# A change to a kernel

A Trainium2 kernel in raw Bass. Each change is traced through the code before it is run; then its result is given, and at the end why.

## The inputs

The reference program's inputs, by name, type and shape:

~~~text
L0_attn_hidden_states: float32 [2, 512, 512]
L0_attn_in_proj_w: float32 [18560, 512]
L0_attn_conv_w: float32 [10240, 1, 4]
L0_attn_conv_b: float32 [10240]
L0_attn_dt_bias: float32 [128]
L0_attn_A_log: float32 [128]
L0_attn_D: float32 [128]
L0_attn_norm_weight: float32 [8192]
L0_attn_out_proj_w: float32 [512, 8192]
L0_ffn_W: float32 [512, 512]
L0_ffn_b: float32 [512]
L0_ffn_A: float32 [64, 512]
L0_ffn_B: float32 [512, 64]
L0_ffn_gate_w: float32 [4, 512]
L0_ffn_gate_b: float32 [4]
~~~

## The kernel

This version passes the check below. Parts that the changes do not touch are left out, as marked.

~~~python
from contextlib import ExitStack
import numpy as np
import concourse.bass as bass
from concourse import mybir
F32 = mybir.dt.float32
F32R = mybir.dt.float32r
ALU = mybir.AluOpType
ACT = mybir.ActivationFunctionType
AXX = mybir.AxisListType.X
P = 128
NB, L, HID = 2, 512, 512
HEADS, HD, STATE, GROUPS, TAPS = 128, 64, 128, 8, 4
INTER = HEADS * HD
GN = GROUPS * STATE
KT = HID // P
NJ = L // P
STEPS = INTER // P
PER_GROUP = STEPS // GROUPS
EPS = 1e-5
RANKS = (8, 16, 32, 64)
MAXR = RANKS[-1]
NR = len(RANKS)
AG = MAXR + NR
# ... lines 24 to 43 stand in the diff
    with ExitStack() as ctx:
        def sb(name, shape, dt=F32):
            return ctx.enter_context(nc.sbuf_tensor(name, shape, dt))
        def sem(name):
            return ctx.enter_context(nc.semaphore(name))
        cs_dram = nc.dram_tensor("cs_rows", [NB, HEADS, L], F32, kind="Internal").ap()
        ident = sb("ident", [P, P])
# ... lines 51 to 55 left out
        w_b_sb = sb("w_b_sb", [MAXR, HID])
        b_row = sb("b_row", [P, HID])
        bg_row = sb("bg_row", [P, NR])
        minus_half = sb("minus_half", [P, NJ])
        xTh = sb("xTh", [P, KT, L], F32R)
        xTl = sb("xTl", [P, KT, L], F32R)
# ... lines 62 to 67 stand in the diff
        raw_o = sb("raw_o", [P, 2, HID])
        wn = sb("wn", [P, HID])
        woh = sb("woh", [P, 2, HID], F32R)
        wol = sb("wol", [P, 2, HID], F32R)
        cs_row = sb("cs_row", [P, 2, 2, L])
        mt = sb("mt", [P, 2, 2, TRIW])
        st = sb("st", [P, 2, 2, NJ, 2])
        stp = sb("stp", [P, 2, NPAR])
        hb = sb("hb", [P, 2, L + TAPS - 1])
        cv = sb("cv", [P, 2, L])
        th = sb("th", [P, 2, L])
# ... lines 79 to 85 left out
        xl = sb("xl", [P, 2, L], F32R)
        sq = sb("sq", [P, 2, L])
# ... lines 88 to 97 stand in the diff
        stats = sb("stats", [P, NJ, 6])
        mv = sb("mv", [P, NJ, 2])
        ve = sb("ve", [P, NJ])
        rstd = sb("rstd", [P, NJ])
        ag = sb("ag", [P, NJ, AG])
        sc = sb("sc", [P, NJ, NR])
        smax = sb("smax", [P, NJ])
        eq = sb("eq", [P, NJ, NR])
# ... lines 106 to 108 left out
        pr = sb("pr", [P, NJ, NR])
        psel = sb("psel", [P, NJ])
# ... lines 111 to 119 stand in the diff
            return ctx.enter_context(nc.psum_tensor(name, [P, L], F32))
        bo = [bank(f"bo{j}") for j in range(NJ)]
        bh, bg, bt, by = bank("bh"), bank("bg"), bank("bt"), bank("by")
# ... lines 123 to 125 left out
        ld_x, ld_pw = sem("ld_x"), sem("ld_pw")
        ld_raw = [sem(f"ld_raw{i}") for i in range(2)]
        ld_rawo = [sem(f"ld_rawo{i}") for i in range(2)]
        ld_cs = [sem(f"ld_cs{i}") for i in range(2)]
        st_cs, st_out = sem("st_cs"), sem("st_out")
        pv, pa, pp, pe_ = sem("pro_dve"), sem("pro_act"), sem("pro_pool"), sem("pro_pe")
        a_hev, a_th, a_tg, a_ex, a_xh, a_sq, a_wh, a_g = (sem(n) for n in (
# ... lines 133 to 140 stand in the diff
            return n * per + (CR + (per if k is None else k))
        def landed(n, u):
            return n * 8 + (16 - 8 * u)
        def apart(eng):
            eng.sem_inc(waited, 1)
        def start(eng, sems):
# ... lines 147 to 182 stand in the diff
            sp.dma_start(b_row[:, :], b_ffn.unsqueeze(0).broadcast_to([P, HID])).then_inc(ld_const, 16)
            sp.dma_start(bg_row[:, :], b_gate.unsqueeze(0).broadcast_to([P, NR])).then_inc(ld_const, 16)
            def load_pair(b, n, par_, src):
                sp.wait_ge(p_wl, did(b * LOADS + (n - 2)))
                sp.dma_start(raw[:, par_, :], src).then_inc(ld_raw[par_], 16)
# ... lines 188 to 194 stand in the diff
                    sp.wait_ge(p_wol, did(b * STEPS + (m - 2)))
                    sp.dma_start(raw_o[:, u, :],
# ... lines 197 to 209 stand in the diff
                sp.dma_start(raw_o[:, 0, :], w_dt).then_inc(ld_pw, 16)
                sp.dma_start(raw_o[:, 1, 0:KT * AG], w_ag).then_inc(ld_pw, 16)
                groups(sp, b, group_slot)
                sp.wait_ge(pv, b * PRO_DVE + PRO_DVE_CS)
                sp.dma_start(cs_dram[bass.ds(b, 1)].rearrange("a h l -> h (a l)"), csT).then_inc(st_cs, 16)
# ... lines 215 to 221 stand in the diff
        @block.scalar
        def _(act):
# ... lines 224 to 226 left out
            def split_hi(b, n, u):
                act.wait_ge(ld_raw[u], landed(b * LOADS + n, u))
                act.activation(wh[:, u, :], raw[:, u, :], ACT.Copy).then_inc(a_wh, 1)
            def evacuate(b, un, u, src):
                act.wait_ge(v_tap, did(b * UNITS + (un - 2), 3))
                act.activation(hb[:, u, TAPS - 1:], src[:, :], ACT.Copy).then_inc(a_hev, 1)
            def tanh_conv(b, un, u):
                act.wait_ge(v_tap, did(b * UNITS + un, 3))
# ... lines 235 to 240 stand in the diff
                    act.wait_ge(t_c, did(b * GROUPS + g))
                    evacuate(b, g * 2 + 1, 1, bg)
                if 1 <= at:
                    act.wait_ge(t_gm, did(b * GROUPS + (g - 1)))
                    for j in range(NJ - 1):
                        e = act.activation(gt[:, bass.ds(g - 1, 1), OFF[j] + P:OFF[j] + TRI[j]]
                                           .rearrange("p a c -> p (a c)"),
                                           bo[j][:, P:TRI[j]], ACT.Copy, scale=0.25)
                    e.then_inc(a_g, 1)
# ... lines 250 to 270 stand in the diff
                    act.wait_ge(t_out, did(b * STEPS + (m - 3)))
                    act.activation(xh[:, 1 - u, :], xg[:, 1 - u, :], ACT.Copy).then_inc(a_xh, 1)
                if has(at, 0):
                    act.wait_ge(t_g, did(b * STEPS + m))
                    act.wait_ge(v_sg, did(b * STEPS + (m - 1)))
                    act.activation(tg[:, :], bg[:, :], ACT.Tanh, scale=0.5).then_inc(a_tg, 1)
                if has(at, -1):
                    act.wait_ge(p_sqa, did(b * STEPS + (m - 3)))
                    act.activation(sq[:, 1 - u, :], xg[:, 1 - u, :], ACT.Square).then_inc(a_sq, 1)
                if has(at, 2):
                    if at >= 0:
                        act.wait_ge(t_g, did(b * STEPS + m))
# ... lines 283 to 290 stand in the diff
                e.then_inc(pa, 1)
# ... lines 292 to 300 stand in the diff
                act.activation(ex[:, :, :], sc[:, :, :], ACT.Exp).then_inc(pa, 1)
                groups(act, b, group_slot)
                slots(act, b, slot, no_end)
        @block.gpsimd
        def _(pool):
# ... lines 306 to 319 left out
            def split_lo(b, n, u):
                pool.wait_ge(a_wh, did(b * LOADS + n))
                pool.tensor_tensor(wl[:, u, :], raw[:, u, :], wh[:, u, :].bitcast(F32), ALU.subtract)\
                    .then_inc(p_wl, 1)
# ... lines 324 to 328 left out
            def first_tap(b, un, u):
                pool.wait_ge(a_hev, did(b * UNITS + un))
                pool.wait_ge(v_h2, did(b * UNITS + (un - 2)))
                pool.wait_ge(p_stp, did(b * UNITS + un))
                apart(pool)
# ... lines 334 to 347 stand in the diff
                    pool.wait_ge(ld_rawo[1 - u], landed(b * STEPS + (m - 1), 1 - u))
                    pool.wait_ge(p_wol, did(b * STEPS + (m - 2)))
# ... lines 350 to 364 left out
                if has(at, -1):
                    pool.wait_ge(a_xh, did(b * STEPS + (m - 1)))
                    pool.tensor_tensor(xl[:, 1 - u, :], xg[:, 1 - u, :], xh[:, 1 - u, :].bitcast(F32),
                                       ALU.subtract).then_inc(p_xl, 1)
# ... lines 369 to 413 stand in the diff
            pe.wait_ge(const_ok, CONST)
            def three(dst, lhs, rhs, stop=True):
                pairs = [(lhs[a], rhs[c]) for a, c in ((0, 0), (0, 1), (1, 0))]
                for n, (a, c) in enumerate(pairs):
                    for k in range(KT):
                        mm = pe.matmul(dst, a(k), c(k), start=(n == 0 and k == 0),
                                       stop=(stop and n == 2 and k == KT - 1))
                return mm
            def weights(w, u, kind):
                return lambda k: w[:, u, (kind * KT + k) * P:(kind * KT + k + 1) * P]
            def tokens(t, j=None):
                return lambda k: t[:, k, :] if j is None else t[:, k, P * j:P * (j + 1)]
            def project(dst, u, kind):
                return three(dst[:, :], (weights(wh, u, kind), weights(wl, u, kind)), (tokens(xTh), tokens(xTl)))
            def group_slot(b, g, u, at):
                if 0 <= at < GROUPS:
                    pe.wait_ge(p_wl, did(b * LOADS + g))
# ... lines 431 to 441 stand in the diff
                    pe.wait_ge(v_g, did(b * GROUPS + (g - 2)))
                    for j in range(NJ):
# ... lines 444 to 450 stand in the diff
                    pe.wait_ge(a_hev, did(b * UNITS + (m + (2 * GROUPS - 1))))
                    project(bh, u, 0).then_inc(t_hs, 1)
                if has(at, -1):
# ... lines 454 to 460 stand in the diff
                                           mt[:, v, h, OFF[j]:OFF[j] + TRI[j]], start=(j == 0),
                                           stop=(j == NJ - 1))
                    mm.then_inc(t_y, 1)
                if has(at, 0):
                    if at == 0:
                        pe.wait_ge(a_hev, did(b * UNITS + (2 * GROUPS - 1)))
                    pe.wait_ge(v_sg, did(b * STEPS + (m - 1)))
                    project(bg, u, 1).then_inc(t_g, 1)
# ... lines 469 to 479 stand in the diff
                    mm.then_inc(t_out, 1)
                if has(at, 0):
                    pe.wait_ge(v_h2, did(b * UNITS + (m + 2 * GROUPS)))
                    pe.wait_ge(v_x, did(b * STEPS + (m - 1)))
                    for j in range(NJ):
                        mm = pe.transpose(bt[:, P * j:P * (j + 1)], h2[:, u, P * j:P * (j + 1)], ident[:, :])
                    mm.then_inc(t_t, 1)
            def group_end(b, g, more):
                pe.wait_ge(p_sqa, did(g * PER_GROUP + (PER_GROUP - 1)))
                pe.wait_ge(v_y1, did(g * PER_GROUP + (PER_GROUP - 1 + more)))
                for j in range(NJ):
# ... lines 491 to 536 stand in the diff
                for k in range(TAPS - 1):
                    if k:
# ... lines 539 to 545 left out
            def group_slot(b, g, u, at):
# ... lines 547 to 549 left out
                if at >= 1:
                    dve.wait_ge(a_g, did(b * GROUPS + (g - 1)))
                    for j in range(NJ):
                        i = dve.scalar_tensor_tensor(
                            out=gt[:, bass.ds(g - 1, 1), OFF[j]:OFF[j] + P].rearrange("p a c -> p (a c)"),
                            in0=bo[j][:, 0:P], scalar=0.25, in1=causal[:, :], op0=ALU.mult, op1=ALU.mult)
                    i.then_inc(v_g, 1)
# ... lines 557 to 565 stand in the diff
                dve.wait_ge(a_ex, did(b * STEPS + m, 2, h + 1))
# ... lines 567 to 584 stand in the diff
                    dve.scalar_tensor_tensor(out=y1[:, :], in0=h2[:, v, :], scalar=stp[:, v, 5:6], in1=by[:, :],
                                             op0=ALU.mult, op1=ALU.add).then_inc(v_y1, 1)
                    dve.wait_ge(v_y1, did(b * STEPS + (m - 1)))
                    dve.wait_ge(p_xl, did(b * STEPS + (m - 3)))
                    dve.wait_ge(a_sq, did(b * STEPS + (m - 3)))
                    dve.tensor_tensor(xg[:, v, :], y1[:, :], sg[:, v, :], ALU.mult).then_inc(v_xg, 1)
                if has(at, 0):
                    dve.wait_ge(t_t, did(b * STEPS + (m - 2)))
                    silu_conv(b, m + 2 * GROUPS, u)
                    dve.wait_ge(a_tg, did(b * STEPS + m))
# ... lines 595 to 617 stand in the diff
                    done[0] += 1
                    ins.then_inc(pv, 1)
# ... lines 620 to 628 stand in the diff
                    tick(dve.bn_aggr(mv[:, j, :], stats[:, j, :]))
# ... lines 630 to 638 stand in the diff
                for j in range(NJ):
                    link(dve.tensor_tensor(xTl[:, :, P * j:P * (j + 1)],
# ... lines 641 to 657 stand in the diff
                dve.wait_ge(p_st, did(b * STEPS - 1))
                link(dve.tensor_scalar(dv, bg[:, :], hp[:, 0:1], None, ALU.add))
# ... lines 660 to 665 stand in the diff
                link(dve.tensor_tensor(pr[:, :, :], ex[:, :, :], over_r(rse[:, :]), ALU.mult))
                link(dve.tensor_reduce(psel[:, :], pr[:, :, :], AXX, ALU.max))
# ... lines 668 to 688 left out
                link(dve.scalar_tensor_tensor(out=dw, in0=dh, scalar=2.0, in1=dm, op0=ALU.mult, op1=ALU.add))
                link(dve.tensor_scalar(dh, dw, nA[:, 1:2], None, ALU.mult))
# ... lines 691 to 713 stand in the diff
    import concourse.bacc as bacc
    from concourse.bass_utils import run_bass_kernel_spmd as run
    np_ = {k.split("_", 1)[1]: np.asarray(v) for k, v in inputs.items()}
    at = {k: np_[k] for k in np_}
# ... lines 718 to 752 left out
~~~

## The check

Each version is built for the chip and then run in the instruction-level simulator with its race detector on. The run must end, and the outputs must be finite and agree with the reference within bounds. A version can fail by a data race, a semaphore race, a deadlock, NaN or inf, wrong values, a read of memory that it has not written, or a refusal by the build. The simulator fills memory that was never written with NaN and refuses most reads of bytes that still belong to an earlier tile.

## Change 1, to the kernel above

~~~diff
--- before.py
+++ after.py
@@ -24,20 +24,26 @@
 TRI = [L - P * j for j in range(NJ)]
 OFF = [sum(TRI[:j]) for j in range(NJ)]
 TRIW = sum(TRI)
+ON_ACT = (0, 1)
+ON_DVE = ((OFF[0], OFF[0] + P), (OFF[1], OFF[1] + P), (OFF[2], TRIW))
 UNITS = 2 * GROUPS + STEPS
 LOADS = GROUPS + STEPS
 NPAR = 7
 SERIES = [1.0 / (2 * k + 1) for k in range(8)]
-PRO_ACT, PRO_POOL, PRO_PE = 6, 5, 6
+PRO_ACT = 6
+(POOL_RSTD, POOL_DT, POOL_AG, POOL_FFN, POOL_ACC), PRO_POOL = range(1, 6), 5
+(PE_XT, PE_DT, PE_AG, PE_FFN, PE_UT, PE_CS, PE_LORA), PRO_PE = range(1, 8), 7
 PRO_DVE_VAR = 2 * NJ + 1
 PRO_DVE_XN = PRO_DVE_VAR + NJ
 PRO_DVE_XT = PRO_DVE_XN + NJ
-PRO_DVE_SC = PRO_DVE_XT + 5
-PRO_DVE_ABS = PRO_DVE_SC + 2
-PRO_DVE_UM = PRO_DVE_ABS + 17
+PRO_DVE_ABS = PRO_DVE_XT + 2
+PRO_DVE_AG = PRO_DVE_ABS + 2
+PRO_DVE_SC = PRO_DVE_AG + 4
+PRO_DVE_UM = PRO_DVE_SC + 16
 PRO_DVE_CS = PRO_DVE_UM + 16
 PRO_DVE_UT = PRO_DVE_CS + 1
-PRO_DVE = PRO_DVE_UT + NJ + 2 * NJ
+PRO_DVE_TAB = PRO_DVE_UT + 2 * NJ
+PRO_DVE = PRO_DVE_TAB + NJ
 CONST = 10
 CR = 4
 def mixer_kernel(nc, x, w_step, w_bc, w_dt, w_out, par, headpar, w_ffn, w_ag, w_b, b_ffn, b_gate, out):
@@ -62,6 +68,7 @@
         gt = sb("gt", [P, GROUPS, TRIW])
         tab = sb("tab", [P, STEPS, 2, NJ, 2])
         acc = sb("acc", [P, NJ, HID])
+        x_all = sb("x_all", [P, NB, NJ, HID])
         raw = sb("raw", [P, 2, 2 * KT * P])
         wh = sb("wh", [P, 2, 2 * KT * P], F32R)
         wl = sb("wl", [P, 2, 2 * KT * P], F32R)
@@ -88,10 +95,8 @@
         sqa = sb("sqa", [P, L])
         ms = sb("ms", [P, NJ])
         rr = sb("rr", [P, NJ])
-        rr2 = sb("rr2", [P, NJ])
         gflat = gt[:, :, :].rearrange("p g c -> p (g c)")
-        xin = gflat[:, 0:NJ * HID].rearrange("p (j d) -> p j d", j=NJ)
-        xn = gflat[:, NJ * HID:2 * NJ * HID].rearrange("p (j d) -> p j d", j=NJ)
+        xn = gflat[:, 0:NJ * HID].rearrange("p (j d) -> p j d", j=NJ)
         raw_f = mt[:, :, :, :].rearrange("p a b c -> p (a b c)")[:, 0:KT * HID]
         whf = wh[:, :, :].rearrange("p a c -> p (a c)")
         wlf = wl[:, :, :].rearrange("p a c -> p (a c)")
@@ -111,9 +116,9 @@
         rpsel = sb("rpsel", [P, NJ])
         msk = sb("msk", [P, NR, NJ])
         seen = sb("seen", [P, NR, NJ])
-        um = sb("um", [P, NJ, MAXR])
-        uT = sb("uT", [MAXR, L])
-        dv, dm, dab, de = cv[:, 0], cv[:, 1], th[:, 0], th[:, 1]
+        um = gflat[:, GROUPS * TRIW - NJ * MAXR:].rearrange("p (j c) -> p j c", j=NJ)
+        uT = gflat[0:MAXR, GROUPS * TRIW - NJ * MAXR - L:GROUPS * TRIW - NJ * MAXR]
+        dv, dm, dab, de = (mt[:, 1, :, :].rearrange("p b c -> p (b c)")[:, L * n:L * (n + 1)] for n in range(4))
         dz, dw, dh, dden = sg[:, 0], sg[:, 1], y1[:, :], xg[:, 0]
         dtT, csT = xg[:, 1], sq[:, 0]
         def bank(name):
@@ -133,8 +138,8 @@
             "a_hev", "a_th", "a_tg", "a_ex", "a_xh", "a_sq", "a_wh", "a_g"))
         p_tap, p_wl, p_stp, p_st, p_wn, p_woh, p_wol, p_xl, p_sqa, p_zero, p_rr = (sem(n) for n in (
             "p_tap", "p_wl", "p_stp", "p_st", "p_wn", "p_woh", "p_wol", "p_xl", "p_sqa", "p_zero", "p_rr"))
-        v_tap, v_h2, v_y1, v_xg, v_sg, v_d, v_m, v_x, v_g, v_ms, v_rr, v_acc = (sem(n) for n in (
-            "v_tap", "v_h2", "v_y1", "v_xg", "v_sg", "v_d", "v_m", "v_x", "v_g", "v_ms", "v_rr", "v_acc"))
+        v_tap, v_h2, v_y1, v_xg, v_sg, v_d, v_m, v_x, v_g, v_ms, v_acc = (sem(n) for n in (
+            "v_tap", "v_h2", "v_y1", "v_xg", "v_sg", "v_d", "v_m", "v_x", "v_g", "v_ms", "v_acc"))
         t_b, t_c, t_gm, t_hs, t_g, t_t, t_y, t_out, t_ss = (sem(n) for n in (
             "t_b", "t_c", "t_gm", "t_hs", "t_g", "t_t", "t_y", "t_out", "t_ss"))
         def did(n, per=1, k=None):
@@ -147,36 +152,39 @@
             for s in sems:
                 eng.sem_inc(s, CR)
         def slots(eng, b, slot, group_end):
-            last = b * GROUPS + (GROUPS - 1)
-            for m in (-2, -1, 0, 1):
-                slot(b, m, m % 2, m, (m - 2) % PER_GROUP, b * GROUPS, False)
+            for m in range(-2, 3):
+                slot(b, m, m % 2, m, (m - 2) % PER_GROUP, m == 2, None)
             with eng.Fori(0, GROUPS - 1) as r:
-                for u in range(2):
-                    slot(b, r * PER_GROUP + (2 + u), u, 2, u, b * GROUPS + r, u == 0)
+                slot(b, r * PER_GROUP + 3, 1, 2, 1, False, None)
                 with eng.Fori(1, PER_GROUP // 2) as q:
                     for u in range(2):
-                        slot(b, r * PER_GROUP + q * 2 + (2 + u), u, 2, q * 2 + u, b * GROUPS + r, False)
+                        slot(b, r * PER_GROUP + q * 2 + (2 + u), u, 2, q * 2 + u, False, None)
                 group_end(b, b * GROUPS + r, 1)
-            for m in range(STEPS + 2 - PER_GROUP, STEPS + 2):
-                slot(b, m, m % 2, m, (m - 2) % PER_GROUP, last, m == STEPS + 2 - PER_GROUP)
-            group_end(b, last, 0)
+                slot(b, r * PER_GROUP + (2 + PER_GROUP), 0, 2, 0, True, b * GROUPS + r)
+            for m in range(STEPS + 3 - PER_GROUP, STEPS + 2):
+                slot(b, m, m % 2, m, (m - 2) % PER_GROUP, False, None)
+            group_end(b, b * GROUPS + (GROUPS - 1), 0)
         def no_end(b, g, more):
             pass
         def has(m, k):
             return 0 <= m + k < STEPS
         def groups(eng, b, slot):
-            slot(b, -1, 1, -1)
-            slot(b, 0, 0, 0)
-            with eng.Fori(0, GROUPS // 2 - 1) as q:
+            for g in (-1, 0, 1):
+                slot(b, g, g % 2, g)
+            with eng.Fori(1, GROUPS // 2 - 1) as q:
                 for u in range(2):
-                    slot(b, q * 2 + (1 + u), (1 + u) % 2, 1)
-            slot(b, GROUPS - 1, (GROUPS - 1) % 2, GROUPS - 1)
-            slot(b, GROUPS, 0, GROUPS)
+                    slot(b, q * 2 + u, u, 2)
+            for g in (GROUPS - 2, GROUPS - 1, GROUPS):
+                slot(b, g, g % 2, g)
+        def xb(b):
+            return x_all[:, bass.ds(b, 1)].rearrange("p b j d -> p (b j) d")
         def bc(ap, j=NJ, n=HD):
             return ap.unsqueeze(3).broadcast_to([P, j, 2, n])
         block = ctx.enter_context(nc.Block())
         @block.sync
         def _(sp):
+            sp.dma_start(x_all[:, :, :, :].rearrange("p b j d -> p (b j) d"),
+                         x.rearrange("b (j p) d -> p (b j) d", p=P)).then_inc(ld_x, 16)
             sp.dma_start(par_sb[:, :, :], par).then_inc(ld_const, 16)
             sp.dma_start(hp[:, :], headpar).then_inc(ld_const, 16)
             sp.dma_start(w_b_sb[:, :], w_b).then_inc(ld_const, 16)
@@ -188,7 +196,7 @@
             def group_slot(b, g, u, at):
                 if at + 1 < GROUPS:
                     load_pair(b, g + 1, (u + 1) % 2, w_bc[bass.ds(g + 1, 1)].rearrange("a p c -> p (a c)"))
-            def slot(b, m, u, at, kk, grp, first):
+            def slot(b, m, u, at, kk, first, ended):
                 if has(at, 2):
                     load_pair(b, m + (2 + GROUPS), u, w_step[bass.ds(m + 2, 1)].rearrange("a p c -> p (a c)"))
                 if has(at, 0):
@@ -197,13 +205,12 @@
                                  w_out[bass.ds(m, 1)].rearrange("a p c -> p (a c)")).then_inc(ld_rawo[u], 16)
                 if has(at, 1):
                     sp.wait_ge(v_d, did(b * STEPS + (m - 1), 2))
+                    sp.wait_ge(a_ex, did(b * STEPS + (m - 1), 2))
                     sp.dma_start(
                         cs_row[:, (u + 1) % 2, :, :].rearrange("p h l -> p (h l)"),
                         cs_dram[bass.ds(b, 1), bass.ds(m * 2 + 2, 2), :].rearrange("a h l -> a (h l)")
                         .broadcast_to([P, 2 * L])).then_inc(ld_cs[(u + 1) % 2], 16)
             with sp.Fori(0, NB) as b:
-                sp.wait_ge(v_m, did(b * STEPS - 1, 2))
-                sp.dma_start(xin, x[bass.ds(b, 1)].rearrange("a (j p) d -> p (a j) d", p=P)).then_inc(ld_x, 16)
                 sp.wait_ge(t_y, did(b * STEPS - 1))
                 sp.dma_start(raw_f, w_ffn).then_inc(ld_pw, 16)
                 sp.wait_ge(p_wol, did(b * STEPS - 1))
@@ -215,7 +222,7 @@
                 sp.wait_ge(st_cs, b * 16 + 16)
                 apart(sp)
                 slots(sp, b, slot, no_end)
-                sp.wait_ge(v_acc, did(b * GROUPS + (GROUPS - 1)))
+                sp.wait_ge(v_acc, did(b * GROUPS + (GROUPS - 1), NJ))
                 sp.dma_start(out[bass.ds(b, 1)].rearrange("a (j p) d -> p (a j) d", p=P), acc[:, :, :])\
                     .then_inc(st_out, 16)
             sp.wait_ge(st_out, NB * 16 + 16)
@@ -235,6 +242,12 @@
                 act.wait_ge(v_h2, did(b * UNITS + (un - 2)))
                 act.activation(th[:, u, :], cv[:, u, :], ACT.Tanh, scale=0.5).then_inc(a_th, 1)
             def group_slot(b, g, u, at):
+                if at + 1 < GROUPS:
+                    if at >= 1:
+                        act.wait_ge(t_c, did(b * GROUPS + (g - 1)))
+                    else:
+                        act.wait_ge(pe_, b * PRO_PE + PE_FFN)
+                    split_hi(b, g + 1, (u + 1) % 2)
                 if 0 <= at < GROUPS:
                     act.wait_ge(t_b, did(b * GROUPS + g))
                     evacuate(b, g * 2, 0, bh)
@@ -250,21 +263,18 @@
                 if 0 <= at < GROUPS:
                     tanh_conv(b, g * 2, 0)
                     tanh_conv(b, g * 2 + 1, 1)
-                if at + 1 < GROUPS:
-                    if at >= 1:
-                        act.wait_ge(t_c, did(b * GROUPS + (g - 1)))
-                    else:
-                        act.wait_ge(pe_, b * PRO_PE + PRO_PE)
-                    split_hi(b, g + 1, (u + 1) % 2)
             def decays(b, m, u, h):
                 act.wait_ge(v_d, did(b * STEPS + m, 2, h + 1))
-                act.activation(mt[:, u, h, :], mt[:, u, h, :], ACT.Exp).then_inc(a_ex, 1)
-            def slot(b, m, u, at, kk, grp, first):
-                if has(at, 0):
-                    decays(b, m, u, 0)
+                for lo, hi in ON_DVE:
+                    act.activation(mt[:, u, h, lo:hi], mt[:, u, h, lo:hi], ACT.Exp)
+                for j in ON_ACT:
+                    e = act.activation(mt[:, u, h, OFF[j] + P:OFF[j] + TRI[j]], cs_row[:, u, h, P * (j + 1):L],
+                                       ACT.Exp, bias=st[:, u, 0, j, h:h + 1])
+                e.then_inc(a_ex, 1)
+            def slot(b, m, u, at, kk, first, ended):
+                if has(at, 0):
                     act.wait_ge(t_hs, did(b * STEPS + m))
                     evacuate(b, m + 2 * GROUPS, u, bh)
-                    decays(b, m, u, 1)
                     tanh_conv(b, m + 2 * GROUPS, u)
                 if has(at, -1):
                     act.wait_ge(v_xg, did(b * STEPS + (m - 1)))
@@ -283,8 +293,11 @@
                     else:
                         act.wait_ge(t_c, did(b * GROUPS + (GROUPS + m)))
                     split_hi(b, m + (2 + GROUPS), u)
+                if has(at, 1):
+                    decays(b, m + 1, 1 - u, 0)
+                    decays(b, m + 1, 1 - u, 1)
             with act.Fori(0, NB) as b:
-                act.wait_ge(pe_, b * PRO_PE + 1)
+                act.wait_ge(pe_, b * PRO_PE + PE_XT)
                 for j in range(NJ):
                     e = act.activation(xTh[:, :, P * j:P * (j + 1)],
                                        bo[j][:, :].rearrange("p (k t) -> p k t", k=KT), ACT.Copy)
@@ -292,9 +305,9 @@
                 act.wait_ge(ld_pw, b * 48 + 48)
                 act.wait_ge(t_g, did(b * STEPS - 1))
                 act.wait_ge(t_out, did(b * STEPS - 1))
-                act.activation(whf, raw_f, ACT.Copy).then_inc(pa, 1)
                 act.activation(woh[:, 0, :], raw_o[:, 0, :], ACT.Copy).then_inc(pa, 1)
                 act.activation(woh[:, 1, 0:KT * AG], raw_o[:, 1, 0:KT * AG], ACT.Copy).then_inc(pa, 1)
+                act.activation(whf, raw_f, ACT.Copy).then_inc(pa, 1)
                 act.wait_ge(pv, b * PRO_DVE + PRO_DVE_ABS)
                 act.activation(de, dab, ACT.Exp, scale=-1.0).then_inc(pa, 1)
                 act.wait_ge(pv, b * PRO_DVE + PRO_DVE_SC)
@@ -334,14 +347,26 @@
                 pool.tensor_scalar(cv[:, u, :], hb[:, u, TAPS - 1:], stp[:, u, TAPS - 1:TAPS],
                                    stp[:, u, TAPS:TAPS + 1], ALU.mult, ALU.add).then_inc(p_tap, 1)
             def group_slot(b, g, u, at):
+                if at + 1 < GROUPS:
+                    split_lo(b, g + 1, (u + 1) % 2)
                 if 0 <= at < GROUPS:
                     unit_params(b, g * 2, 0)
                     unit_params(b, g * 2 + 1, 1)
                     first_tap(b, g * 2, 0)
                     first_tap(b, g * 2 + 1, 1)
-                if at + 1 < GROUPS:
-                    split_lo(b, g + 1, (u + 1) % 2)
-            def slot(b, m, u, at, kk, grp, first):
+            def slot(b, m, u, at, kk, first, ended):
+                if ended is not None:
+                    rms(ended)
+                if has(at, 1):
+                    if has(at, -1):
+                        pool.wait_ge(v_x, did(b * STEPS + (m - 1)))
+                    else:
+                        pool.wait_ge(v_x, did(b * STEPS - 1))
+                        pool.wait_ge(pv, b * PRO_DVE + PRO_DVE_TAB)
+                    apart(pool)
+                    pool.tensor_copy(st[:, 1 - u].rearrange("p a j h -> p (a j h)"),
+                                     tab[:, bass.ds(m + 1, 1)].rearrange("p s a j h -> p (s a j h)"))\
+                        .then_inc(p_st, 1)
                 if has(at, 0):
                     first_tap(b, m + 2 * GROUPS, u)
                 if has(at, -1):
@@ -369,45 +394,37 @@
                 if has(at, 1):
                     if has(at, -1):
                         pool.wait_ge(v_y1, did(b * STEPS + (m - 1)))
-                        pool.wait_ge(v_x, did(b * STEPS + (m - 1)))
-                    else:
-                        pool.wait_ge(v_x, did(b * STEPS - 1))
-                        pool.wait_ge(pv, b * PRO_DVE + PRO_DVE)
                     unit_params(b, m + (2 * GROUPS + 1), 1 - u)
-                    apart(pool)
-                    pool.tensor_copy(st[:, 1 - u].rearrange("p a j h -> p (a j h)"),
-                                     tab[:, bass.ds(m + 1, 1)].rearrange("p s a j h -> p (s a j h)"))\
-                        .then_inc(p_st, 1)
                 if has(at, 2):
                     split_lo(b, m + (2 + GROUPS), u)
-            def group_end(b, g, more):
-                pool.wait_ge(t_ss, did(g))
+            def rms(g):
+                pool.wait_ge(v_ms, did(g))
+                pool.tensor_tensor(rr[:, :], ms[:, :], minus_half[:, :], ALU.pow).then_inc(p_rr, 1)
                 apart(pool)
                 pool.memset(sqa[:, :], 0.0).then_inc(p_zero, 1)
                 pool.wait_ge(p_zero, did(g) + 1)
-                pool.wait_ge(v_ms, did(g))
-                pool.tensor_tensor(rr[:, :], ms[:, :], minus_half[:, :], ALU.pow).then_inc(p_rr, 1)
             pool.wait_ge(p_zero, CR + 1)
             pool.wait_ge(ld_const, 80)
             pool.tensor_scalar(par_sb[:, :, 5:6], par_sb[:, :, 5:6], 0.5, 1.0, ALU.mult, ALU.mult)\
                 .then_inc(const_ok, 1)
             pool.wait_ge(const_ok, CONST)
             with pool.Fori(0, NB) as b:
-                pool.wait_ge(ld_x, b * 16 + 16)
-                pool.wait_ge(st_out, b * 16 + 16)
-                for j in range(NJ):
-                    e = pool.tensor_tensor(acc[:, j, :], xin[:, j, :], b_row[:, :], ALU.add)
-                e.then_inc(pp, 1)
                 pool.wait_ge(pv, b * PRO_DVE + PRO_DVE_VAR)
                 pool.tensor_tensor(rstd[:, :], ve[:, :], minus_half[:, :], ALU.pow).then_inc(pp, 1)
                 pool.wait_ge(pa, b * PRO_ACT + 4)
-                pool.tensor_tensor(wlf, raw_f, whf.bitcast(F32), ALU.subtract).then_inc(pp, 1)
                 pool.tensor_tensor(wol[:, 0, :], raw_o[:, 0, :], woh[:, 0, :].bitcast(F32), ALU.subtract)\
                     .then_inc(pp, 1)
                 pool.tensor_tensor(wol[:, 1, 0:KT * AG], raw_o[:, 1, 0:KT * AG],
                                    woh[:, 1, 0:KT * AG].bitcast(F32), ALU.subtract).then_inc(pp, 1)
+                pool.tensor_tensor(wlf, raw_f, whf.bitcast(F32), ALU.subtract).then_inc(pp, 1)
+                pool.wait_ge(ld_x, 16)
+                pool.wait_ge(st_out, b * 16 + 16)
+                for j in range(NJ):
+                    e = pool.tensor_tensor(acc[:, j, :], xb(b)[:, j, :], b_row[:, :], ALU.add)
+                e.then_inc(pp, 1)
                 groups(pool, b, group_slot)
-                slots(pool, b, slot, group_end)
+                slots(pool, b, slot, no_end)
+                rms(b * GROUPS + (GROUPS - 1))
         @block.tensor
         def _(pe):
             start(pe, (t_b, t_c, t_gm, t_hs, t_g, t_t, t_y, t_out, t_ss))
@@ -431,11 +448,16 @@
                     if at >= 1:
                         pe.wait_ge(a_hev, did(b * UNITS + (g * 2 - 2)))
                     else:
-                        pe.wait_ge(pv, b * PRO_DVE + PRO_DVE)
+                        pe.wait_ge(pv, b * PRO_DVE + PRO_DVE_AG)
                     project(bh, u, 0).then_inc(t_b, 1)
                     if at >= 1:
                         pe.wait_ge(a_hev, did(b * UNITS + (g * 2 - 1)))
                     project(bg, u, 1).then_inc(t_c, 1)
+                if at == 0:
+                    lora_turned(b)
+                if at == 1:
+                    scan_rows_turned(b)
+                    pe.wait_ge(pv, b * PRO_DVE + PRO_DVE)
                 if at >= 1:
                     pe.wait_ge(v_h2, did(b * UNITS + (g * 2 - 1)))
                     pe.wait_ge(a_g, did(b * GROUPS + (g - 2)))
@@ -444,7 +466,24 @@
                         mm = pe.matmul(bo[j][:, 0:TRI[j]], h2[:, 0, P * j:P * (j + 1)], h2[:, 1, P * j:L],
                                        start=True, stop=True)
                     mm.then_inc(t_gm, 1)
-            def slot(b, m, u, at, kk, grp, first):
+            def lora_turned(b):
+                pe.wait_ge(pv, b * PRO_DVE + PRO_DVE_UM)
+                pe.wait_ge(v_x, did(b * STEPS - 1))
+                apart(pe)
+                for j in range(NJ):
+                    mm = pe.transpose(bt[0:MAXR, P * j:P * (j + 1)], um[:, j, :], ident[:, :])
+                mm.then_inc(pe_, 1)
+            def scan_rows_turned(b):
+                pe.wait_ge(pv, b * PRO_DVE + PRO_DVE_UT)
+                pe.wait_ge(v_ms, did(b * GROUPS - 1))
+                for dst, src in ((bt, csT), (by, dtT)):
+                    for j in range(NJ):
+                        mm = pe.transpose(dst[:, P * j:P * (j + 1)], src[:, P * j:P * (j + 1)], ident[:, :])
+                mm.then_inc(pe_, 1)
+                for j in range(NJ):
+                    mm = pe.matmul(bo[j][:, :], uT[:, P * j:P * (j + 1)], w_b_sb[:, :], start=False, stop=True)
+                mm.then_inc(pe_, 1)
+            def slot(b, m, u, at, kk, first, ended):
                 v = 1 - u
                 if has(at, 0):
                     pe.wait_ge(p_wl, did(b * LOADS + (m + GROUPS)))
@@ -454,7 +493,8 @@
                     pe.wait_ge(v_m, did(b * STEPS + (m - 1), 2))
                     pe.wait_ge(v_x, did(b * STEPS + (m - 1)))
                     pe.wait_ge(v_y1, did(b * STEPS + (m - 2)))
-                    pe.wait_ge(v_ms, did(grp - 1))
+                    if ended is not None:
+                        pe.wait_ge(v_ms, did(ended))
                     for j in range(NJ):
                         for h in range(2):
                             mm = pe.matmul(by[HD * h:HD * (h + 1), P * j:L], xt[:, v, j, HD * h:HD * (h + 1)],
@@ -469,11 +509,12 @@
                 if has(at, -2):
                     pe.wait_ge(p_xl, did(b * STEPS + (m - 2)))
                     pe.wait_ge(p_wol, did(b * STEPS + (m - 2)))
-                    if first:
-                        pe.wait_ge(v_acc, did(grp - 1))
+                    if first and ended is None:
                         pe.wait_ge(a_g, did(b * GROUPS + (GROUPS - 1)))
                         pe.wait_ge(v_g, did(b * GROUPS + (GROUPS - 1)))
                     for j in range(NJ):
+                        if ended is not None:
+                            pe.wait_ge(v_acc, did(ended, NJ, j + 1))
                         for n, (a, c) in enumerate(((xh, woh), (xh, wol), (xl, woh))):
                             mm = pe.matmul(bo[j][:, :], a[:, u, P * j:P * (j + 1)], c[:, u, :],
                                            start=(first and n == 0), stop=False, skip_group_check=True)
@@ -491,46 +532,33 @@
                     mm = pe.matmul(by[:, j:j + 1], sqa[:, P * j:P * (j + 1)], ones[:, 0:1], start=True, stop=True)
                 mm.then_inc(t_ss, 1)
             with pe.Fori(0, NB) as b:
-                pe.wait_ge(v_acc, did(b * GROUPS - 1))
+                pe.wait_ge(v_acc, did(b * GROUPS - 1, NJ))
                 pe.wait_ge(pv, b * PRO_DVE + PRO_DVE_XN)
                 for j in range(NJ):
                     for k in range(KT):
                         mm = pe.transpose(bo[j][:, P * k:P * (k + 1)], xn[:, j, P * k:P * (k + 1)], ident[:, :])
                 mm.then_inc(pe_, 1)
                 pe.wait_ge(pv, b * PRO_DVE + PRO_DVE_XT)
-                pe.wait_ge(pp, b * PRO_POOL + PRO_POOL)
+                pe.wait_ge(pp, b * PRO_POOL + POOL_DT)
+                pe.wait_ge(v_sg, did(b * STEPS - 1))
+                three(bg[:, :], tuple((lambda k, w=w: w[:, 0, P * k:P * (k + 1)]) for w in (woh, wol)),
+                      (tokens(xTh), tokens(xTl))).then_inc(pe_, 1)
+                pe.wait_ge(pp, b * PRO_POOL + POOL_AG)
                 pe.wait_ge(a_hev, did(b * UNITS - 1))
                 for j in range(NJ):
                     mm = three(bh[:, AG * j:AG * (j + 1)], (tokens(xTh, j), tokens(xTl, j)),
                                tuple((lambda k, w=w: w[:, 1, AG * k:AG * (k + 1)]) for w in (woh, wol)))
                 mm.then_inc(pe_, 1)
-                pe.wait_ge(v_sg, did(b * STEPS - 1))
-                three(bg[:, :], tuple((lambda k, w=w: w[:, 0, P * k:P * (k + 1)]) for w in (woh, wol)),
-                      (tokens(xTh), tokens(xTl))).then_inc(pe_, 1)
-                for j in range(NJ):
-                    three(bo[j][:, :], (tokens(xTh, j), tokens(xTl, j)),
-                          tuple((lambda k, w=w: w[:, HID * k:HID * (k + 1)]) for w in (whf, wlf)), stop=False)
-                pe.wait_ge(pv, b * PRO_DVE + PRO_DVE_UM)
-                pe.wait_ge(v_x, did(b * STEPS - 1))
-                apart(pe)
-                for j in range(NJ):
-                    mm = pe.transpose(bt[0:MAXR, P * j:P * (j + 1)], um[:, j, :], ident[:, :])
-                mm.then_inc(pe_, 1)
-                pe.wait_ge(pv, b * PRO_DVE + PRO_DVE_UT)
-                for j in range(NJ):
-                    mm = pe.matmul(bo[j][:, :], uT[:, P * j:P * (j + 1)], w_b_sb[:, :], start=False, stop=True)
-                mm.then_inc(pe_, 1)
-                pe.wait_ge(pv, b * PRO_DVE + PRO_DVE_CS)
-                pe.wait_ge(v_ms, did(b * GROUPS - 1))
-                for dst, src in ((bt, csT), (by, dtT)):
-                    for j in range(NJ):
-                        mm = pe.transpose(dst[:, P * j:P * (j + 1)], src[:, P * j:P * (j + 1)], ident[:, :])
+                pe.wait_ge(pp, b * PRO_POOL + POOL_FFN)
+                for j in range(NJ):
+                    mm = three(bo[j][:, :], (tokens(xTh, j), tokens(xTl, j)),
+                               tuple((lambda k, w=w: w[:, HID * k:HID * (k + 1)]) for w in (whf, wlf)), stop=False)
                 mm.then_inc(pe_, 1)
                 groups(pe, b, group_slot)
                 slots(pe, b, slot, group_end)
         @block.vector
         def _(dve):
-            start(dve, (v_tap, v_h2, v_y1, v_xg, v_sg, v_d, v_m, v_x, v_g, v_ms, v_rr, v_acc))
+            start(dve, (v_tap, v_h2, v_y1, v_xg, v_sg, v_d, v_m, v_x, v_g, v_ms, v_acc))
             dve.wait_ge(const_ok, CONST)
             def taps(b, un, u):
                 dve.wait_ge(p_tap, did(b * UNITS + un))
@@ -557,9 +585,12 @@
                 if 0 <= at < GROUPS:
                     silu_conv(b, g * 2, 0)
                     silu_conv(b, g * 2 + 1, 1)
+                if at == 0:
+                    prologue_end(b)
             def exponents(b, m, u, h):
                 for j in range(NJ):
-                    i = dve.tensor_scalar(mt[:, u, h, OFF[j]:OFF[j] + TRI[j]], cs_row[:, u, h, P * j:L],
+                    n = P if j in ON_ACT else TRI[j]
+                    i = dve.tensor_scalar(mt[:, u, h, OFF[j]:OFF[j] + n], cs_row[:, u, h, P * j:P * j + n],
                                           st[:, u, 0, j, h:h + 1], 0.0, ALU.add, ALU.min)
                 i.then_inc(v_d, 1)
             def masked(b, m, u, h, kk):
@@ -567,18 +598,18 @@
                 dve.tensor_tensor(mt[:, u, h, :], mt[:, u, h, :],
                                   gt[:, bass.ds(kk, 1), :].rearrange("p a c -> p (a c)"),
                                   ALU.mult).then_inc(v_m, 1)
-            def slot(b, m, u, at, kk, grp, first):
+            def slot(b, m, u, at, kk, first, ended):
                 v = 1 - u
                 if at == 0:
                     dve.wait_ge(a_g, did(b * GROUPS + (GROUPS - 1)))
                     dve.wait_ge(v_g, did(b * GROUPS + (GROUPS - 1)))
-                if has(at, 0):
-                    dve.wait_ge(ld_cs[u], landed(b * STEPS + m, u))
-                    dve.wait_ge(p_st, did(b * STEPS + m))
-                    dve.wait_ge(t_y, did(b * STEPS + (m - 2)))
-                    exponents(b, m, u, 0)
-                    exponents(b, m, u, 1)
+                if ended is not None:
+                    mean_square(ended)
+                if has(at, 0):
                     masked(b, m, u, 0, kk)
+                if ended is not None:
+                    add_group(ended)
+                if has(at, 0):
                     taps(b, m + 2 * GROUPS, u)
                 if has(at, -1):
                     dve.wait_ge(t_y, did(b * STEPS + (m - 1)))
@@ -595,23 +626,28 @@
                     dve.scalar_tensor_tensor(out=sg[:, u, :], in0=tg[:, :], scalar=1.0, in1=bg[:, :],
                                              op0=ALU.add, op1=ALU.mult).then_inc(v_sg, 1)
                     masked(b, m, u, 1, kk)
+                if has(at, 1):
+                    dve.wait_ge(ld_cs[v], landed(b * STEPS + (m + 1), v))
+                    dve.wait_ge(p_st, did(b * STEPS + (m + 1)))
+                    dve.wait_ge(t_y, did(b * STEPS + (m - 1)))
+                    exponents(b, m + 1, v, 0)
+                    exponents(b, m + 1, v, 1)
+                if has(at, 0):
                     dve.wait_ge(t_t, did(b * STEPS + m))
                     dve.wait_ge(t_y, did(b * STEPS + (m - 2)))
                     dve.tensor_tensor(xt[:, u, :, :].rearrange("p j (h c) -> p j h c", h=2),
                                       bt[:, :].rearrange("p (j h c) -> p j h c", j=NJ, h=2),
                                       bc(st[:, u, 1, :, :]), ALU.mult).then_inc(v_x, 1)
-            def group_end(b, g, more):
+            def mean_square(g):
                 dve.wait_ge(t_ss, did(g))
-                dve.tensor_scalar(ms[:, :], by[:, 0:NJ], 0.25 / (INTER // GROUPS), EPS, ALU.mult, ALU.add)\
+                dve.tensor_scalar(ms[:, :], by[:, 0:NJ], 1.0 / (INTER // GROUPS), 4 * EPS, ALU.mult, ALU.add)\
                     .then_inc(v_ms, 1)
+            def add_group(g):
                 dve.wait_ge(p_rr, did(g))
-                dve.tensor_scalar(rr2[:, :], rr[:, :], 0.5, None, ALU.mult).then_inc(v_rr, 1)
-                dve.wait_ge(v_rr, did(g))
                 dve.wait_ge(t_out, did(g * PER_GROUP + (PER_GROUP - 1)))
                 for j in range(NJ):
-                    i = dve.scalar_tensor_tensor(out=acc[:, j, :], in0=bo[j][:, :], scalar=rr2[:, j:j + 1],
-                                                 in1=acc[:, j, :], op0=ALU.mult, op1=ALU.add)
-                i.then_inc(v_acc, 1)
+                    dve.scalar_tensor_tensor(out=acc[:, j, :], in0=bo[j][:, :], scalar=rr[:, j:j + 1],
+                                             in1=acc[:, j, :], op0=ALU.mult, op1=ALU.add).then_inc(v_acc, 1)
             def prologue(b):
                 done = [0]
                 def tick(ins):
@@ -620,9 +656,10 @@
                 def link(ins):
                     tick(ins)
                     dve.wait_ge(pv, b * PRO_DVE + done[0])
-                dve.wait_ge(ld_x, b * 16 + 16)
-                for j in range(NJ):
-                    tick(dve.bn_stats(stats[:, j, :], xin[:, j, :]))
+                dve.wait_ge(ld_x, 16)
+                dve.wait_ge(v_m, did(b * STEPS - 1, 2))
+                for j in range(NJ):
+                    tick(dve.bn_stats(stats[:, j, :], xb(b)[:, j, :]))
                 dve.wait_ge(pv, b * PRO_DVE + done[0])
                 apart(dve)
                 for j in range(NJ):
@@ -630,9 +667,9 @@
                 dve.wait_ge(pv, b * PRO_DVE + done[0])
                 link(dve.tensor_scalar(ve[:, :], mv[:, :, 1], EPS, None, ALU.add))
                 assert done[0] == PRO_DVE_VAR
-                dve.wait_ge(pp, b * PRO_POOL + 2)
-                for j in range(NJ):
-                    link(dve.tensor_scalar(xn[:, j, :], xin[:, j, :], mv[:, j, 0:1], rstd[:, j:j + 1],
+                dve.wait_ge(pp, b * PRO_POOL + POOL_RSTD)
+                for j in range(NJ):
+                    link(dve.tensor_scalar(xn[:, j, :], xb(b)[:, j, :], mv[:, j, 0:1], rstd[:, j:j + 1],
                                            ALU.subtract, ALU.mult))
                 assert done[0] == PRO_DVE_XN
                 dve.wait_ge(pa, b * PRO_ACT + 1)
@@ -641,17 +678,8 @@
                                            bo[j][:, :].rearrange("p (k t) -> p k t", k=KT),
                                            xTh[:, :, P * j:P * (j + 1)].bitcast(F32), ALU.subtract))
                 assert done[0] == PRO_DVE_XT
-                dve.wait_ge(pe_, b * PRO_PE + 2)
-                link(dve.tensor_copy(ag[:, :, :].rearrange("p j c -> p (j c)"), bh[:, 0:NJ * AG]))
-                link(dve.tensor_tensor(sc[:, :, :], ag[:, :, MAXR:AG],
-                                       bg_row[:, :].unsqueeze(1).broadcast_to([P, NJ, NR]), ALU.add))
-                link(dve.tensor_reduce(smax[:, :], sc[:, :, :], AXX, ALU.max))
-                over_r = lambda t: t.unsqueeze(2).broadcast_to([P, NJ, NR])
-                link(dve.tensor_tensor(eq[:, :, :], sc[:, :, :], over_r(smax[:, :]), ALU.is_equal))
-                link(dve.tensor_tensor(sc[:, :, :], sc[:, :, :], over_r(smax[:, :]), ALU.subtract))
-                assert done[0] == PRO_DVE_SC
-                dve.wait_ge(pe_, b * PRO_PE + 3)
-                dve.wait_ge(a_th, did(b * UNITS - 1))
+                dve.wait_ge(pe_, b * PRO_PE + PE_DT)
+                dve.wait_ge(t_y, did(b * STEPS - 1))
                 dve.wait_ge(a_sq, did(b * STEPS - 1))
                 dve.wait_ge(p_xl, did(b * STEPS - 1))
                 dve.wait_ge(p_sqa, did(b * STEPS - 1))
@@ -660,6 +688,16 @@
                 link(dve.scalar_tensor_tensor(out=dab, in0=dv, scalar=-1.0, in1=dv, op0=ALU.mult, op1=ALU.max))
                 assert done[0] == PRO_DVE_ABS
                 link(dve.tensor_scalar(dm, dv, 0.0, None, ALU.max))
+                dve.wait_ge(pe_, b * PRO_PE + PE_AG)
+                link(dve.tensor_copy(ag[:, :, :].rearrange("p j c -> p (j c)"), bh[:, 0:NJ * AG]))
+                assert done[0] == PRO_DVE_AG
+                link(dve.tensor_tensor(sc[:, :, :], ag[:, :, MAXR:AG],
+                                       bg_row[:, :].unsqueeze(1).broadcast_to([P, NJ, NR]), ALU.add))
+                link(dve.tensor_reduce(smax[:, :], sc[:, :, :], AXX, ALU.max))
+                over_r = lambda t: t.unsqueeze(2).broadcast_to([P, NJ, NR])
+                link(dve.tensor_tensor(eq[:, :, :], sc[:, :, :], over_r(smax[:, :]), ALU.is_equal))
+                link(dve.tensor_tensor(sc[:, :, :], sc[:, :, :], over_r(smax[:, :]), ALU.subtract))
+                assert done[0] == PRO_DVE_SC
                 dve.wait_ge(pa, b * PRO_ACT + PRO_ACT)
                 link(dve.tensor_reduce(se[:, :], ex[:, :, :], AXX, ALU.add))
                 link(dve.reciprocal(rse[:, :], se[:, :]))
@@ -691,23 +729,26 @@
                 link(dve.tensor_tensor_scan(csT, ones[:, :], dh, 0.0, ALU.mult, ALU.add))
                 link(dve.tensor_scalar(dtT, dw, 0.5, None, ALU.mult))
                 assert done[0] == PRO_DVE_CS
-                dve.wait_ge(pe_, b * PRO_PE + 4)
-                link(dve.tensor_copy(uT[:, :], bt[0:MAXR, :]))
+                dve.wait_ge(pe_, b * PRO_PE + PE_UT)
+                link(dve.tensor_copy(uT, bt[0:MAXR, :]))
                 assert done[0] == PRO_DVE_UT
-                dve.wait_ge(pe_, b * PRO_PE + 5)
-                for j in range(NJ):
-                    link(dve.tensor_tensor(acc[:, j, :], bo[j][:, :], acc[:, j, :], ALU.add))
-                dve.wait_ge(pe_, b * PRO_PE + 6)
+            def prologue_end(b):
+                dve.wait_ge(pe_, b * PRO_PE + PE_CS)
                 for kind, src, sign in ((0, bt, -1.0), (1, by, 1.0)):
                     for j in range(NJ):
-                        link(dve.tensor_scalar(tab[:, :, kind, j, :],
-                                               src[:, P * j:P * (j + 1)].rearrange("p (i h) -> p i h", h=2),
-                                               sign, None, ALU.mult))
-                assert done[0] == PRO_DVE
+                        dve.tensor_scalar(tab[:, :, kind, j, :],
+                                          src[:, P * j:P * (j + 1)].rearrange("p (i h) -> p i h", h=2),
+                                          sign, None, ALU.mult).then_inc(pv, 1)
+                dve.wait_ge(pe_, b * PRO_PE + PE_LORA)
+                dve.wait_ge(pp, b * PRO_POOL + POOL_ACC)
+                for j in range(NJ):
+                    dve.tensor_tensor(acc[:, j, :], bo[j][:, :], acc[:, j, :], ALU.add).then_inc(pv, 1)
             with dve.Fori(0, NB) as b:
                 prologue(b)
                 groups(dve, b, group_slot)
-                slots(dve, b, slot, group_end)
+                slots(dve, b, slot, no_end)
+                mean_square(b * GROUPS + (GROUPS - 1))
+                add_group(b * GROUPS + (GROUPS - 1))
 _HEADS = [h for i in range(STEPS) for h in (16 * (i // 8) + i % 8, 16 * (i // 8) + i % 8 + 8)]
 _INS = ["x", "w_step", "w_bc", "w_dt", "w_out", "par", "headpar", "w_ffn", "w_ag", "w_b", "b_ffn", "b_gate"]
 def kernel(**inputs):
~~~

### Trace

1. Hunks in diff order.
 - Constants: `ON_ACT`, `ON_DVE`, named prologue counts, `PRO_PE` 6→7.
 - Buffers: `x_all` added; `rr2` and `xin` gone; `xn` moves to gflat 0:2048; `um` and `uT` move to the end of `gt`; `dv, dm, dab, de` move into `mt[:,1]`. `v_rr` is gone.
 - Loops: `slots` and `groups` are re-peeled, and `ended` replaces `grp`.
 - SP: one x load; the `cs_row` load also waits `a_ex`.
 - ACT: `split_hi` goes first in a group slot; `decays` runs one slot early, with two blocks computed straight from `cs_row`.
 - Pool: the `st` copy goes first; `rms` replaces `group_end`; the prologue is reordered.
 - PE: `lora_turned` and `scan_rows_turned` move into group slots 0 and 1; `v_acc` is awaited per bank.
 - DVE: exponents run one slot early; `mean_square`, `add_group` and `prologue_end` are split out.

2. Prologue counts. After XT: dv, dab (+2 = ABS); dm, the ag copy (+2 = AG); sc, smax, eq, subtract (+4 = SC). The old 17 to UM loses dm, giving 16. UT is +1, the tab copies 2*4 = 8 give TAB, and four acc adds give `PRO_DVE`. ACT: xTh 1, woh 2 and 3, whf 4, de 5, ex 6; Pool's wait at 4 covers whf. Pool: rstd, DT, AG, FFN, ACC = 1..5. PE: XT, DT, AG, FFN, UT, CS, LORA = 1..7 in issue order. All agree.

3. Loops. `slots`: m = -2..2; then r = 0 gives 3, 4..9, group_end, 10; r = 6 gives 51, 52..57, end, 58; the tail is 59..65. No slot is lost. `kk` equals (m-2)%8 throughout: 1 at 8r+3, 0 at 8r+10. `groups`: -1, 0, 1; q = 1, 2 gives 2..5; then 6, 7, 8. Parity holds.

4. Do the aliases in `gt` collide? TRIW = 1280, so gflat has 10240 columns. `um` is 9984:10240 and `uT` 9472:9984, both inside group 7 (from 8960). `xn` is 0:2048, groups 0 and 1. Prior-batch readers are the `masked` calls, and the prologue waits `v_m`. Group 0 is rewritten after `t_gm`, which PE signals after the transposes of xn; group 7 is rewritten in slot 8, after the uT matmuls of slot 1. Closed.

5. `raw_f` is mt 0:2048; `mt[:,1]` starts at 2560 and the four rows end at 4608, so they are disjoint. The first write of dv follows `t_y` of step 63. Exponents of step 0 overwrite `raw_f`; DVE has by then passed `PE_CS`, which follows `POOL_FFN` and so both reads of `raw_f`.

6. Do csT and dtT live long enough? They sit in `sq[:,0]` and `xg[:,1]`. Group work uses hb, cv, th and h2, not these. PE reads both in group slot 1. SP's store is awaited through `st_cs` before its slots, and the first Square into `sq[:,0]` comes at m = 1, behind that chain. Closed.

7. PSUM in the moved transposes. `bt`: `lora_turned` waits `v_x` of the old batch; `scan_rows_turned` waits UT, after DVE's copy out. `by` waits the last `v_ms`. `bg` and `bh` are reprojected after `PRO_DVE_AG`, when dv and ag have been read. The bo groups stay open across the projections, but those use other banks, and the Trainium skill says `first_mm` clears only its own bank and quadrants; uT with `start=False` therefore adds. G matmuls restart bo after `PRO_DVE`, which includes the acc adds.

8. Is there a circle? DVE's prologue waits `PE_UT`; PE needs p_wl(0) and AG for that, neither needing DVE's groups. `prologue_end` waits CS and LORA; PE in slot 1 needs p_wl(1) and a_hev(0), a_hev(1). ACT and Pool split load 1 at the front of slot 0, before any tanh or tap. Pool's ACC needs only `ld_x` and the old store. Closed.

9. Early decays, slot m for step m+1. Pool copies st(m+1) after v_x(m-1). ACT also reads st through `bias=`; DVE's `masked(...,1)` waits a_ex(m-1) before v_x(m-1), so the copy is ordered after ACT's read. `cs_row`: SP waits v_d(m-1) and a_ex(m-1). `mt`: exponents wait t_y(m-1), and ACT waits v_d. For m = -1 the row is 0, `ld_cs[0]` is 16 and TAB is awaited; m = 62 feeds step 63. ACT reaches decays(m+1) after its `split_hi`, and masked(m+1) comes in the next slot, so no cycle.

10. Ranges: ON_DVE is 0:128, 512:640, 896:1280; ACT writes 128:512 from cs 128:512 and 640:896 from cs 256:512. They cover 1280 exactly. The missing `min` concerns only later tokens, where the cumulative decay difference is nonpositive. Bias is [P,1] fp32, legal for ScalarE.

11. Group ends. PE's group_end(g) follows slot 8g+9. At slot 8g+10 DVE takes mean_square, Pool forms rr after `v_ms`, and DVE adds after `p_rr` and t_out(8g+7). Does rr get overwritten early? v_ms(g) follows add_group(g-1) on DVE's strict FIFO, and PE had waited v_acc for those banks. The `sqa` memset follows v_ms, hence t_ss. `ms` is rewritten after p_rr(g-1). PE's `by` write waits v_ms(ended). Each bo[j] waits 4*ended+4+j+1; the last increment matches `did(.., NJ)`. The algebra: 0.5*(S/4n+e)^-0.5 = (S/n+4e)^-0.5.

12. Moved waits. Dropping the `a_th` wait is matched by dab and de leaving th. Pool's unit_params loses v_x and pv, but the st copy earlier in the same slot on the queue takes both.

13. Space. Large printed buffers, in KiB: 20.5 (ident, w_b, b_row, xT) + 40 gt + 4 tab + 8 acc + 16 x_all + 24 raw/wh/wl + 14 raw_o/wn/woh/wol + 8 cs_row + 20 mt + 12 hb/cv/th + 8 xl/sq + 2 sqa = 176.5. The names h2, y1, sg, tg, xg, xt and xh, judged by their use, add about 24; ones, causal and par about 4.7. That is 205.2 KiB, near 210,100 bytes; small tensors add about 2,100, giving about 212,200 against about 212,800 (about 208 KiB). Some declarations are left out, so the sum is an estimate: tight, but under. Moving um and uT frees 3 KiB.

14. Weighing. No unordered access, cycle or wrong count was found. The riskiest new access is ACT's read of `st` and `cs_row` in `decays`; `sp.wait_ge(a_ex, ...)` and the a_ex wait ahead of v_x close it. The remaining doubt is the tight SBUF total. The forecast is a pass.

Verdict before the run: it passes the check (chance of passing: 81 in 100).

### Result

The version passed the check.

## Why change 1 passed

A near version failed with a data race:

~~~text
RaceCondition: Single-core race (core 0)
WRITE(cs_row) without proper synchronization with prior op READ(cs_row) which is Activation instruction #81, but this WRITE is only synchronized with Activation instructions through #76. The current op is SDMA packets on HWDGE queue of SP (qSPDynamicHW) engines 0,1,2,3,4,5,6,7,8,9,10,11,12,13,14,15 (#26 on engine 0).
Prior Instruction I-968 : ACT Activation out=[dt.float32@mt_set+640:[[5120, 128], [1, 256]]] in=[dt.float32@cs_row_set+256:[[2048, 128], [1, 256]], dt.float32@st_set+2:[[32, 128], [1, 1]], 1, 0] func=ActivationFunctionType.Exp  update:S[a_ex]++1
[cut]
~~~

From that version to this one (the hunks that bear on the fault; 8 others are left out):

~~~diff
--- before.py
+++ after.py
@@ -207,4 +206,5 @@
                 if has(at, 1):
                     sp.wait_ge(v_d, did(b * STEPS + (m - 1), 2))
+                    sp.wait_ge(a_ex, did(b * STEPS + (m - 1), 2))
                     sp.dma_start(
                         cs_row[:, (u + 1) % 2, :, :].rearrange("p h l -> p (h l)"),
~~~

The risk is early reuse of `cs_row`. DVE's `exponents` used to be its only printed reader, so SP's wait on `v_d` covered the reload. In this change ACT's `decays` also reads it directly: `cs_row[:, u, h, P * (j + 1):L]`. ACT does so only after `act.wait_ge(v_d, ...)`. So `v_d` alone lets SP overwrite a row just as ACT begins to read it.

`sp.wait_ge(a_ex, did(b * STEPS + (m - 1), 2))` closes this. The load for step m+1 fills the half that step m-1 used, and the second `a_ex` increment of m-1 sits on ACT's last read for that step. The ACT queue is strict FIFO, as the Trainium skill states.

The near version has the `v_d` wait but not this one. Its message names SP's DMA as the WRITE and an ACT Exp as the prior READ. That Exp reads `cs_row_set+256`, writes `mt_set+640`, and takes its bias from `st_set+2`: half 0, h = 0, j = 1. SP was synchronized only through ACT #76, and the read is #81. The rule applied is the message's own: a write must be ordered after the prior read.

`st` is ordered through `masked`, which waits `a_ex` before `v_x`, and Pool copies `st` after `v_x`.

On a chip. No chip run of this version is shown, and a pass in the simulator leaves that open.

The trace in hindsight. The forecast was right, for the right cause. Step 9 decided it, and step 14 named the `a_ex` wait. Step 8 is false where it says "Pool's ACC needs only `ld_x` and the old store". In Pool's queue it also stands behind the waits on `PRO_DVE_VAR` and on `pa` count 4. Neither needs the group slots, so there is still no circle. Step 10's "nonpositive" rests on the sign of the decay, whose lines are left out. Step 13 is an estimate over left-out declarations. The pass settles both for this build and the checked inputs.

To carry over. When work moves so that a second engine reads a DMA-filled double buffer directly, check that the reload waits for that engine's last read, not only for the engine that read it before.
